# Node tiles widened from 125 to 128 rows with a zero-padded last tile, and the first loads split over two DMA queues

A Trainium2 kernel in raw Bass, reviewed for correctness before it was run.

## The reference

~~~python
import numpy as np
import jax
import jax.numpy as jnp
def _softmax(x, axis=-1):
    return jax.nn.softmax(x, axis=axis)
def _gelu(x):
    return jax.nn.gelu(x, approximate=True)
def _silu(x):
    return jax.nn.silu(x)
def _sigmoid(x):
    return jax.nn.sigmoid(x)
def _layernorm(x, axis=-1, eps=1e-05):
    m = jnp.mean(x, axis=axis, keepdims=True)
    v = jnp.var(x, axis=axis, keepdims=True)
    return (x - m) / jnp.sqrt(v + eps)
def _scatter_add(tgt, idx, src, axis=0):
    return tgt.at[idx].add(src)
def _segment_sum(src, seg, n):
    return jax.ops.segment_sum(src, seg, n)
kernel_name = 'mk_gnn_resnorm_d1_gnn_r8_fbd0d4'
def setup_inputs(seed: int=0):
    np.random.seed(seed)
    _w = jnp.asarray
    def _rec_inputs():
        import jax
        import jax.numpy as jnp
        _gk = jax.random.key(seed)
        x = -0.0002117 + 1 * jax.random.normal(jax.random.fold_in(_gk, 1), (1250, 1024), jnp.float32)
        src = jax.random.randint(jax.random.fold_in(_gk, 2), (40000,), 0, 1250, jnp.int32)
        dst = jnp.minimum((1250 * jax.random.uniform(jax.random.fold_in(_gk, 3), (40000,)) ** 2.0).astype(jnp.int32), 9999)
        _o = jnp.argsort(dst, stable=True)
        src = src[_o]
        dst = dst[_o]
        return (x, src, dst)
    x, src, dst = _rec_inputs()
    def _L0_gnn_setup():
        import jax, jax.numpy as jnp
        import numpy as np
        N_NODES = 3125
        N_EDGES = 50000
        D = 1024
        def _sage_layer(h, edge_src, edge_dst, deg_inv, W_self, W_neigh, b):
            msg = h[edge_src]
            agg = jax.ops.segment_sum(msg, edge_dst, num_segments=h.shape[0])
            mean = agg * deg_inv[:, None]
            return h @ W_self + mean @ W_neigh + b
        key = jax.random.key(seed)
        ks = jax.random.split(key, 8)
        s = 1.0 / np.sqrt(D)
        return {'x': jax.random.normal(ks[0], (N_NODES, D), dtype=jnp.float32), 'edge_src': jax.random.randint(ks[1], (N_EDGES,), 0, N_NODES, dtype=jnp.int32), 'edge_dst': jax.random.randint(ks[2], (N_EDGES,), 0, N_NODES, dtype=jnp.int32), 'W_self0': jax.random.normal(ks[3], (D, D), dtype=jnp.float32) * s, 'W_neigh0': jax.random.normal(ks[4], (D, D), dtype=jnp.float32) * s, 'b0': jnp.zeros((D,), dtype=jnp.float32), 'W_self1': jax.random.normal(ks[5], (D, D), dtype=jnp.float32) * s, 'W_neigh1': jax.random.normal(ks[6], (D, D), dtype=jnp.float32) * s, 'b1': jnp.zeros((D,), dtype=jnp.float32)}
    _L0_gnn_all = _L0_gnn_setup()
    _L0_gnn_in = {k: v for k, v in _L0_gnn_all.items() if k in ('W_self0', 'W_neigh0', 'b0', 'W_self1', 'W_neigh1', 'b1')}
    del _L0_gnn_all
    return {'x': x, 'src': src, 'dst': dst, 'L0_gnn_W_self0': _L0_gnn_in['W_self0'], 'L0_gnn_W_neigh0': _L0_gnn_in['W_neigh0'], 'L0_gnn_b0': _L0_gnn_in['b0'], 'L0_gnn_W_self1': _L0_gnn_in['W_self1'], 'L0_gnn_W_neigh1': _L0_gnn_in['W_neigh1'], 'L0_gnn_b1': _L0_gnn_in['b1']}
def reference(x, src, dst, L0_gnn_W_self0, L0_gnn_W_neigh0, L0_gnn_b0, L0_gnn_W_self1, L0_gnn_W_neigh1, L0_gnn_b1):
    import jax
    import jax.numpy as jnp
    def _L0_gnn_ref(x, edge_src, edge_dst, W_self0, W_neigh0, b0, W_self1, W_neigh1, b1):
        import jax, jax.numpy as jnp
        import numpy as np
        N_NODES = 3125
        N_EDGES = 50000
        D = 1024
        def _sage_layer(h, edge_src, edge_dst, deg_inv, W_self, W_neigh, b):
            msg = h[edge_src]
            agg = jax.ops.segment_sum(msg, edge_dst, num_segments=h.shape[0])
            mean = agg * deg_inv[:, None]
            return h @ W_self + mean @ W_neigh + b
        N = x.shape[0]
        deg = jax.ops.segment_sum(jnp.ones_like(edge_dst, dtype=x.dtype), edge_dst, num_segments=N)
        deg_inv = 1.0 / jnp.maximum(deg, 1.0)
        h = jax.nn.relu(_sage_layer(x, edge_src, edge_dst, deg_inv, W_self0, W_neigh0, b0))
        out = _sage_layer(h, edge_src, edge_dst, deg_inv, W_self1, W_neigh1, b1)
        return out
    x = _layernorm(x + _L0_gnn_ref(x, src, dst, L0_gnn_W_self0, L0_gnn_W_neigh0, L0_gnn_b0, L0_gnn_W_self1, L0_gnn_W_neigh1, L0_gnn_b1), axis=-1)
    return x
_drawn_inputs = setup_inputs
def setup_inputs(seed=0):
    import zlib
    import numpy as np
    out = dict(_drawn_inputs(seed))
    spreads = {'L0_gnn_b0': (0.0, 0.1), 'L0_gnn_b1': (0.0, 0.1)}
    factors = {}
    for name, (base, spread) in spreads.items():
        noise = np.random.default_rng([zlib.crc32(name.encode()), seed]).standard_normal(out[name].shape)
        drawn = base * np.exp(spread * noise) if base else spread * noise
        out[name] = jnp.asarray(drawn.astype(out[name].dtype))
    for name, factor in factors.items():
        out[name] = (out[name] * factor).astype(out[name].dtype)
    return out
~~~

## The kernel before

This version passed the check below.

Parts that the change does not touch are left out, as marked.

~~~python
from contextlib import ExitStack
import concourse.bass as bass
from concourse import mybir
ALU = mybir.AluOpType
ACT = mybir.ActivationFunctionType
AX = mybir.AxisListType
F32 = mybir.dt.float32
F16 = mybir.dt.float16
I32 = mybir.dt.int32
U16 = mybir.dt.uint16
RMAX = bass.bass_isa.ReduceOp.max
P = 128
WIN = 24
CK = 2
GR = 2
RING = 4
HOT = 8
LOT = 8
def gnn_kernel(nc, x, src, dst, Wn0, Ws0, b0, Wn1, Ws1, b1, out):
    N, D = x.shape
    E = src.shape[0]
    TP = 125
    JT = N // TP
    KT = D // P
    HD = D // 2
    GE = CK * TP
    NG = E // GE
    NWIN = -(-N // WIN)
    NPAD = NWIN * WIN
    HN = JT * WIN
    assert N == TP * JT and D == P * KT and E == GE * NG and HD <= 512 and HN <= 512
    CH = [420, 420, N - 840]
    CO = [0, 420, 840]
    DEG = (6, 7, 2)
    SELF = (4, 5, 3)
    BLK = JT * P
    RE = GR * GE
    NR = NG // GR
    GT = NG // JT
    EARLY = HOT
    LATE = NG - EARLY - (JT - 1) * GT
    GK = GT // KT
    IT = JT // 2
    SAME = 7
    assert GT == GK * KT and GT % HOT == 0 and GT == 2 * LOT and LATE % HOT == 0 and 0 < LATE <= GT and NR * RE == E
    assert SAME * GE + 2 * (GE - 1) <= 2048 + GE
    with ExitStack() as ctx:
        def sb(name, shape, dt):
            return ctx.enter_context(nc.sbuf_tensor(name, shape, dt))
        def sem(name):
            return ctx.enter_context(nc.semaphore(name))
        xz = sb("xz", [P, 2 * JT * D], F16)
        zh = sb("zh", [P, KT + 1, 2, BLK], F16)
        wn = sb("wn", [P, KT + 1, 2, D], F16)
        ws = sb("ws", [P, KT + 1, 2, D], F16)
        A = sb("A", [P, JT, NPAD], U16)
        scratch = sb("scratch", [P, 5120], F16)
        lohot = sb("lohot", [P, HOT, CK, P], F16)
        table = sb("table", [P, 5, GR * CK, NR], F32)
        basebc = sb("basebc", [P, NG], F32)
        base_i = sb("base_i", [1, NG], I32)
        iota_lo = sb("iota_lo", [P, P], F16)
        iota_q = sb("iota_q", [P, HN], F16)
        ident = sb("ident", [P, P], F32)
        ones = sb("ones", [P, P], F32)
        ones16 = sb("ones16", [P, P], F16)
        dinvT = sb("dinvT", [P, JT], F32)
        b0c = sb("b0c", [P, KT], F32)
# ... lines 69 to 71 left out
        S = sb("S", [P, 64], F32)
        nwin_i = sb("nwin_i", [1, 2], I32)
        SG = sb("SG", [P, 2, GR], F32)
        fl = sb("fl", [P, 8], F32)
        st = sb("st", [P, 2, 12], F32)
        mv = sb("mv", [P, 2, 2], F32)
        ln = sb("ln", [P, 2, 4], F32)
        ps = ctx.enter_context(nc.psum_tensor("ps", [P, 8, 512], F32))
        xT = [xz[:, i * KT * N:(i + 1) * KT * N].rearrange("p (k n) -> p k n", k=KT) for i in range(2)]
        z1 = [xz[0:TP, i * JT * D:(i + 1) * JT * D].rearrange("p (j d) -> p j d", j=JT) for i in range(2)]
        zflat = zh[:].rearrange("p k h n -> p (k h n)")
        xraw = zflat[:, 0:2 * JT * D].bitcast(F32).rearrange("p (j d) -> p j d", j=JT)
        lo, q, hi, dcol, inside = (table[:, i] for i in range(5))
        dinvbc = table[:].rearrange("p a k g -> p (a k g)")[:, 0:N]
        AF = A[:].bitcast(F16)
        A32 = A[:].bitcast(I32)
        QH = HOT * CK * HN
        qhot = scratch[:, 0:QH].rearrange("p (s c n) -> p s c n", s=HOT, c=CK)
        stage = scratch[:, QH:QH + RING * HN].bitcast(U16).rearrange("p (s j w) -> p s j w", s=RING, j=JT)
        stage32 = scratch[:, QH:QH + RING * HN].bitcast(I32).rearrange("p (s j w) -> p s j w", s=RING, j=JT)
        pre = scratch[:, 0:2 * 3 * 420].bitcast(F32).rearrange("p (n c) -> p n c", n=3)
        h32 = scratch[:, 2 * 3 * 420:4 * 3 * 420].bitcast(F32).rearrange("p (n c) -> p n c", n=3)
        dp = scratch[0:TP, 0:2 * N].bitcast(F32).rearrange("p (j n) -> p j n", j=JT)
        eraw = xz[0:NR, 0:4 * RE].bitcast(I32).rearrange("p (t e) -> p t e", t=2)
        ef = xz[0:NR, 4 * RE:8 * RE].bitcast(F32).rearrange("p (t e) -> p t e", t=2)
        eb = xz[0:NR, 8 * RE:8 * RE + 4 * NG].bitcast(F32).rearrange("p (a g h) -> p a g h", a=2, h=GR)
        lt = xz[:, 8 * RE + 4 * NG:8 * RE + 10 * NG].bitcast(F32).rearrange("p (a g) -> p a g", a=3)
        gflag = lt[:, 2]
        unread = xz[:, 16 * D:17 * D]
        wnf = wn[:].rearrange("p k h d -> p k (h d)").bitcast(F32)
        b1bc = wnf[0:TP, 0, :]
        xres = [wnf[0:TP, 1 + i, :] for i in range(2)]
        ybuf = [wnf[0:TP, 3 + i, :] for i in range(2)]
        obuf = [wnf[0:TP, 5 + i, :] for i in range(2)]
        def raw(w, k, n=1):
            return w[:, k + 1:k + 1 + n].rearrange("p k h d -> p k (h d)").bitcast(F32)
        rounded = scratch[0:TP, 0:NPAD]
        left = scratch[0:TP, NPAD:2 * NPAD]
        rest = nc.dram_tensor("rest", [TP, JT, NPAD], F16).ap()
        slices = lohot[0:TP].rearrange("p s c n -> p (s c n)")[:, 0:2 * CH[0]].rearrange("p (i n) -> p i n", i=2)
        def bank(b, n=2):
            return ps[:, b:b + n, :].rearrange("p b c -> p (b c)")
        col = {}
        def c(name, rows=P):
            i = col.setdefault(name, len(col))
            assert i < 64, name
            return S[0:rows, i:i + 1]
        edges_in = sem("edges_in")
        x_in = [sem(f"x_in{j}") for j in range(JT)]
        wn0_in = [sem(f"wn0_in{k}") for k in range(KT // 2)]
        w_in = {n: sem(f"{n}_in") for n in ("ws0", "wn1", "ws1")}
        b0_in = sem("b0_in")
        b1_in = sem("b1_in")
        consts_ready = sem("consts_ready")
        A_zeroed = sem("A_zeroed")
# ... lines 127 to 172 left out
        o_ready = [sem(f"o_ready{h}") for h in range(2)]
        o_stored = [sem(f"o_stored{i}") for i in range(2)]
        rest_made = sem("rest_made")
        rest_step = sem("rest_step")
# ... lines 177 to 179 left out
        block = ctx.enter_context(nc.Block())
        WN = {"wn0": (wn, ws, Wn0), "ws0": (ws, ws, Ws0), "wn1": (wn, wn, Wn1), "ws1": (ws, ws, Ws1)}
        ORDER = ["x", "b0", "wn0", "ws0", "wn1", "h", "ws1"]
        SPLIT = ["wn0", "ws0", "wn1", "ws1"]
        MC = {"x": 0} | {n: JT + KT * m for m, n in enumerate(SPLIT)}
        def load_weights(eng, name):
            _, buf, dram = WN[name]
            d = dram.rearrange("(k p) d -> p k d", p=P)
            for k in range(0, KT, 2):
                landed = wn0_in[k // 2] if name == "wn0" else w_in[name]
                eng.dma_start(raw(buf, k, 2), d[:, k:k + 2, :]).then_inc(landed, 16)
        def low_part(eng, name, k):
            n = SPLIT.index(name)
            eng.wait_ge(w_high, n * KT + k + 1)
            w, wr, _ = WN[name]
            eng.scalar_tensor_tensor(w[:, bass.ds(k, 1), 1, :].rearrange("p k d -> p (k d)"),
                                     wr[:, bass.ds(k + 1, 1)].rearrange("p k h d -> p (k h d)").bitcast(F32),
                                     c("s_" + name),
                                     w[:, bass.ds(k, 1), 0, :].rearrange("p k d -> p (k d)"),
                                     ALU.mult, ALU.subtract).then_inc(w_low, 1)
        UNITS, TILES = 3, 3 + 3 * KT
        def load_slices(eng, turn, start, width):
            for j in range(JT):
                if not (isinstance(turn, int) and turn == 0 and j < 2):
                    eng.wait_ge(rest_used, JT * turn + j - 1)
                eng.dma_start(slices[:, j % 2, 0:width], rest[:, j, bass.ds(start, width)]).then_inc(rest_in[j % 2], 16)
        def slice_in(eng, turn, j):
            eng.wait_ge(rest_in[j % 2], 16 * (turn * (JT // 2) + j // 2 + 1))
            return slices[:, j % 2]
        def apart(eng):
            eng.sem_inc(passed, 1)
        @block.sync
        def _(sp):
            sp.dma_start(eraw[:, 0, :], dst.rearrange("(g e) -> g e", e=RE)).then_inc(edges_in, 16)
            sp.dma_start(eraw[:, 1, :], src.rearrange("(g e) -> g e", e=RE)).then_inc(edges_in, 16)
            for j in range(JT):
                sp.dma_start(xraw[0:TP, j, :], x[j * TP:(j + 1) * TP, :]).then_inc(x_in[j], 16)
            load_weights(sp, "wn0")
            sp.dma_start(b0c[:], b0.rearrange("(f p) -> p f", p=P), allow_slow_non_contiguous=True).then_inc(b0_in, 16)
            sp.wait_ge(w_low, KT)
            load_weights(sp, "ws0")
            sp.wait_ge(panel_ready, 2 * JT)
            load_weights(sp, "wn1")
            sp.wait_ge(table_ready, 1)
            nwin = sp.value_load(nwin_i[0:1, 0:1], min_val=1, max_val=NWIN)
            with sp.If(nwin > 1):
                for j in range(JT):
                    sp.wait_ge(rest_made, j + 1)
                    sp.dma_start(rest[:, j, :], left).then_inc(rest_stored, 16)
                sp.wait_ge(rest_stored, 16 * JT)
                for n in range(3):
                    load_slices(sp, n, CO[n], CH[n])
                with sp.Fori(0, KT) as f:
                    for n in range(3):
                        load_slices(sp, UNITS + 3 * f + n, CO[n], CH[n])
            sp.wait_ge(unit_ready, 3 * KT)
            load_weights(sp, "ws1")
            sp.wait_ge(panel_ready, 3 * JT)
            sp.dma_start(b1bc, b1.rearrange("(a d) -> a d", a=1).to_broadcast([TP, D])).then_inc(b1_in, 16)
            def load_row(i, r, first=False):
                if not first:
                    sp.wait_ge(y_part, 2 * i + r - 1)
                sp.dma_start(xres[r], x[bass.ds((2 * i + r) * TP, TP), :]).then_inc(x_again[r], 16)
            def store_row(i, r):
                for h in (1, 0):
                    half = slice(h * HD, (h + 1) * HD)
                    sp.wait_ge(o_ready[h], 2 * i + r + 1)
                    apart(sp)
                    sp.dma_start(out[bass.ds((2 * i + r) * TP, TP), half], obuf[r][:, half]).then_inc(o_stored[r], 16)
            def tile_slices(t):
                with sp.If(nwin > 1):
                    load_slices(sp, TILES + t, t * TP, TP)
            for r in range(2):
                load_row(0, r, True)
            for r in range(2):
                tile_slices(r)
            with sp.Fori(0, IT - 1) as i:
                for r in range(2):
                    load_row(i + 1, r)
                    store_row(i, r)
                    tile_slices(2 * i + 2 + r)
            for r in range(2):
                store_row(IT - 1, r)
            for r in range(2):
                sp.wait_ge(o_stored[r], 32 * IT)
        @block.gpsimd
        def _(pool):
            own = [0]
# ... lines 268 to 271 left out
            link(pool.memset(ones[:], 1.0))
            link(pool.memset(ones16[:], 1.0))
            link(pool.affine_select(out=ident[:], in_=ones[:], compare_op=ALU.is_equal, fill=0.0, base=0,
                                    pattern=[[-1, P]], channel_multiplier=1))
            link(pool.memset(mx[:], 0.0))
            pool.iota(iota_lo[:], [[1, P]], base=0, channel_multiplier=0,
                      allow_small_or_imprecise_dtypes=True).then_inc(consts_ready, 1)
            pool.iota(iota_q[:], [[1, HN]], base=0, channel_multiplier=0,
                      allow_small_or_imprecise_dtypes=True).then_inc(consts_ready, 1)
            pool.memset(A32, 0).then_inc(A_zeroed, 1)
            pool.wait_ge(table_ready, 1)
            nwin = pool.value_load(nwin_i[0:1, 0:1], min_val=1, max_val=NWIN)
            def add(s, r, first, base):
                if not first:
                    pool.wait_ge(counts_added, s)
# ... lines 287 to 290 left out
            def adds(i):
# ... lines 292 to 294 left out
                for r in range(LOT):
                    add(LOT * i + r, r % RING, isinstance(i, int) and i == 0 and r == 0, bases[r])
            def low_ws0(k, step):
                v = ws[:, bass.ds(k + 1, 1)].rearrange("p k h d -> p (k h d)").bitcast(F32)
                if step == 0:
                    pool.wait_ge(w_high, KT + k + 1)
                    pool.tensor_tensor(v, v, c("s_ws0").to_broadcast([P, 1, D]), ALU.mult).then_inc(ws0_scaled, 1)
                else:
                    pool.wait_ge(ws0_scaled, k + 1)
                    pool.tensor_tensor(ws[:, bass.ds(k, 1), 1, :].rearrange("p k d -> p (k d)"), v,
                                       ws[:, bass.ds(k, 1), 0, :].rearrange("p k d -> p (k d)"),
                                       ALU.subtract).then_inc(w_low, 1)
            def spread(n):
                pool.wait_ge(maxes_ready, n + 1)
                pool.partition_all_reduce(c("all" + ORDER[n]), c("max" + ORDER[n]), P, RMAX).then_inc(max_spread, 1)
            spread(0)
            pool.wait_ge(A_zeroed, 1)
            for i in range(EARLY // LOT):
                adds(i)
            spread(1)
            spread(2)
            with pool.Fori(EARLY // LOT, (EARLY + 3 * GT + GT // 2) // LOT) as i:
                adds(i)
            spread(3)
            for i in range((EARLY + 3 * GT + GT // 2) // LOT, (EARLY + 4 * GT) // LOT):
                adds(i)
            pool.wait_ge(scale_ready, 3)
            with pool.Fori(4, JT - 3) as t:
                for m in range(2):
                    adds(EARLY // LOT + t * (GT // LOT) + m)
                    low_ws0(t - 4, m)
            with pool.Fori(EARLY // LOT + (JT - 3) * (GT // LOT), NG // LOT) as i:
                adds(i)
            with pool.If(nwin > 1):
                with pool.Fori(1, nwin) as w:
                    with pool.Fori(0, NG // RING) as i:
                        for r in range(RING):
                            add(w * NG + RING * i + r, r, False, w * (WIN // 2))
            for n in range(4, 7):
                spread(n)
            pool.wait_ge(b1_in, 16)
            def residual(i):
                for r in range(2):
                    pool.wait_ge(x_again[r], 16 * (i + 1))
                    pool.tensor_tensor(xres[r], xres[r], b1bc, ALU.add).then_inc(xb_ready, 1)
            with pool.Fori(0, IT) as i:
                residual(i)
        @block.tensor
        def _(pe):
            pe.wait_ge(consts_ready, 2)
            for t in range(2):
                pe.wait_ge(edges_float, t + 1)
                for b in range(GR * CK):
                    ins = pe.transpose(ps[0:TP, 6 + t, b * NR:(b + 1) * NR], ef[:, t, b * TP:(b + 1) * TP],
                                       ident[0:NR, 0:NR])
                ins.then_inc(edges_turned, 1)
            pe.wait_ge(edges_diag, 1)
            pe.matmul(ps[:, 5, 0:2 * NG], ones[0:NR, :], eb.rearrange("p a g h -> p (a g h)"), start=True,
                      stop=True).then_inc(edges_spread, 1)
            def count(s, r, slot, banks):
                pe.wait_ge(onehots_made, s + 1)
                if not (isinstance(s, int) and s < banks):
                    pe.wait_ge(counts_copied, s - banks + 1)
                for k in range(CK):
                    ins = pe.matmul(ps[0:TP, 8 - banks + r, 0:HN], lohot[0:TP, slot, k, 0:TP],
                                    qhot[0:TP, slot, k, :],
                                    start=(k == 0), stop=(k == CK - 1))
                ins.then_inc(counts_ready, 1)
            for j in range(JT):
                pe.wait_ge(x_in[j], 16)
                if j == 2:
                    pe.wait_ge(table_ready, 1)
                if j >= 3:
                    pe.wait_ge(panel_out, j - 2)
                for k in range(KT):
                    b, o = divmod(k * P, 512)
                    ins = pe.transpose(ps[:, 2 * (j % 3) + b, o:o + TP], xraw[0:TP, j, k * P:(k + 1) * P],
                                       ident[0:TP, 0:TP])
                ins.then_inc(panel_ready, 1)
# ... lines 374 to 376 left out
            def panel(i, r, lhs, w, layer):
                t = 2 * i + r
                pe.wait_ge(panel_out, (1 + layer) * JT + t - 1)
                if layer == 1 and isinstance(t, int) and t == 1:
                    pe.wait_ge(pre_ready, 3 * KT)
                for k in range(KT):
# ... lines 383 to 426 left out
            def neighbour_part(f, n, with_rest):
                for j in range(JT):
                    z = [zflat[0:TP, bass.ds((2 * f + 2 + a) * BLK + j * P, P)] for a in range(2)]
                    if with_rest:
                        r = slice_in(pe, UNITS + 3 * f + n, j)
                        for a in range(2):
                            ins = pe.matmul(ps[:, n, 0:CH[n]], z[a], r[:, 0:CH[n]], start=(j == 0 and a == 0),
                                            stop=False)
                        ins.then_inc(rest_used, 1)
                    for a in range(2):
                        ins = pe.matmul(ps[:, n, 0:CH[n]], z[a], AF[0:TP, j, CO[n]:CO[n] + CH[n]],
                                        start=(j == 0 and a == 0 and not with_rest), stop=(j == JT - 1 and a == 1))
                ins.then_inc(unit_ready, 1)
            pe.wait_ge(counts_copied, nwin * NG)
            for n in range(3):
                if n == 2:
                    pe.wait_ge(panel_out, 2 * JT)
                self_part(0, n)
            def neighbours(with_rest):
                for n in range(3):
                    for j in range(JT):
                        if with_rest:
                            r = slice_in(pe, n, j)
                            pe.matmul(ps[:, DEG[n], 0:CH[n]], ones16[0:TP, :], r[:, 0:CH[n]], start=(j == 0),
                                      stop=False).then_inc(rest_used, 1)
                        ins = pe.matmul(ps[:, DEG[n], 0:CH[n]], ones16[0:TP, :], AF[0:TP, j, CO[n]:CO[n] + CH[n]],
                                        start=(j == 0 and not with_rest), stop=(j == JT - 1))
                    ins.then_inc(deg_ready, 1)
                neighbour_part(0, 0, with_rest)
                neighbour_part(0, 1, with_rest)
                pe.wait_ge(deg_read, 3)
                neighbour_part(0, 2, with_rest)
                with pe.Fori(1, KT) as f:
                    for n in range(3):
                        self_part(f, n)
                        neighbour_part(f, n, with_rest)
            pe.wait_ge(A_ready, 1)
            with pe.If(nwin > 1):
                neighbours(True)
            with pe.Else():
                neighbours(False)
            pe.wait_ge(w_low, 3 * KT)
            pe.wait_ge(pre_ready, 3 * KT - 1)
            node_tiles(lambda a, k, t: zh[:, k, a, bass.ds(t * TP, TP)], wn, 1)
            pe.wait_ge(w_low, 4 * KT)
            def tile(i, r, first, with_rest):
                t = 2 * i + r
                g = 4 * (1 - r)
                if not first:
                    pe.wait_ge(y_part, t - 1)
                elif r == 1:
                    pe.wait_ge(panel_out, 3 * JT)
                for k in range(KT):
                    for a, bs in ((0, (0, 1)), (1, (0,))):
                        for b in bs:
                            for half in range(2):
                                ins = pe.matmul(ps[0:TP, g + half, :], zh[:, k, a, bass.ds(t * TP, TP)],
                                                ws[:, k, b, half * HD:(half + 1) * HD],
                                                start=(k == 0 and a == 0 and b == 0),
                                                stop=(k == KT - 1 and a == 1))
                ins.then_inc(self_ready, 1)
                if first and r == 0:
                    pe.wait_ge(panel_out, 3 * JT)
                elif not first:
                    pe.wait_ge(y_ready, 2 * t - 2)
                if with_rest:
# ... lines 493 to 500 left out
                for half in range(2):
                    for j in range(JT):
                        for b in range(2):
                            ins = pe.matmul(ps[0:TP, g + 2 + half, :], AF[0:TP, j, bass.ds(t * TP, TP)],
                                            z1[b][:, j, half * HD:(half + 1) * HD],
                                            start=(j == 0 and b == 0 and not with_rest),
                                            stop=(j == JT - 1 and b == 1))
                    ins.then_inc(out_ready, 1)
            def tiles(with_rest):
                tile(0, 0, True, with_rest)
                tile(0, 1, True, with_rest)
                with pe.Fori(1, IT) as i:
                    for r in range(2):
                        tile(i, r, False, with_rest)
# ... lines 515 to 519 left out
        def _(act):
            def take(s, r, banks):
                act.wait_ge(counts_ready, s + 1)
                if not (isinstance(s, int) and s < RING):
                    act.wait_ge(counts_added, s - RING + 1)
                act.activation(stage[0:TP, r], ps[0:TP, 8 - banks + r % banks, 0:HN].rearrange("p (j w) -> p j w", j=JT),
                               ACT.Copy).then_inc(counts_copied, 1)
            act.wait_ge(consts_ready, 2)
            for j in range(JT):
                act.wait_ge(x_in[j], 16)
                act.activation(unread[0:TP], xraw[0:TP, j, :], ACT.Abs,
                               accum_out=mx[0:TP, j:j + 1]).then_inc(sums_done, 1)
                act.wait_ge(sums_done, j + 1)
            for s in range(4):
                take(s, s % RING, 2)
            act.wait_ge(scale_ready, 1)
            for j in range(JT):
                act.wait_ge(panel_ready, j + 1)
                act.activation(xT[0][:, :, j * TP:(j + 1) * TP],
                               bank(2 * (j % 3)).rearrange("p (k n) -> p k n", n=P)[:, :, 0:TP],
                               ACT.Copy, scale=c("s_x")).then_inc(high_ready, 1)
                for s in {0: (4, 5), 1: (6,), 2: (7,)}.get(j, ()):
                    take(s, s % RING, 2)
                for k in {1: (0,), 2: (1,), 3: (2,), 4: (3,), 5: (4,), 6: (5, 6), 7: (7,)}.get(j, ()):
                    act.wait_ge(wn0_in[k // 2], 16)
                    act.activation(wn[:, KT, 0, :], raw(ws, k).rearrange("p k d -> p (k d)"), ACT.Abs,
                                   accum_out=mx[:, MC["wn0"] + k:MC["wn0"] + k + 1]).then_inc(sums_done, 1)
                    act.wait_ge(sums_done, JT + k + 1)
            def split(name, k):
# ... lines 549 to 629 left out
            panels(4, 1)
            def finish(i, r, first):
                t = 2 * i + r
                act.wait_ge(var_ready, t + 1)
                act.activation(ln[0:TP, r, 1:2], ln[0:TP, r, 0:1], ACT.Sqrt).then_inc(std_ready, 1)
                act.wait_ge(shift_ready, t + 1)
                if not first:
                    act.wait_ge(o_stored[r], 32 * i)
                act.activation(obuf[r][:, 0:HD], ybuf[r][:, 0:HD], ACT.Identity, bias=ln[0:TP, r, 3:4],
                               scale=ln[0:TP, r, 2:3]).then_inc(o_ready[0], 1)
            finish(0, 0, True)
            finish(0, 1, True)
            with act.Fori(1, IT) as i:
                for r in range(2):
                    finish(i, r, False)
        @block.vector
        def _(dve):
            own = [0]
            def link(ins):
                own[0] += 1
                ins.then_inc(dve_step, 1)
                dve.wait_ge(dve_step, own[0])
            dve.wait_ge(edges_in, 32)
            for t in range(2):
                dve.tensor_copy(ef[:, t, :], eraw[:, t, :]).then_inc(edges_float, 1)
            dve.wait_ge(edges_float, 2)
            rows = ef[:, 0, :].rearrange("p (h e) -> p h e", h=GR)
            least, top = SG[0:NR, 0], SG[0:NR, 1]
            link(dve.tensor_reduce(least, rows, AX.X, ALU.min))
            link(dve.tensor_reduce(top, rows, AX.X, ALU.max))
            dve.wait_ge(consts_ready, 2)
            for m in range(2):
                for h in range(GR):
                    ins = dve.tensor_scalar(eb[:, m, :, h], ident[0:NR, 0:NR], SG[0:NR, m, h:h + 1], None, ALU.mult)
            ins.then_inc(edges_diag, 1)
            dve.wait_ge(edges_turned, 2)
            lov, hiv, dv = lo[0:TP], hi[0:TP], dcol[0:TP]
            srcp = ps[0:TP, 7, 0:GR * CK * NR].rearrange("p (k g) -> p k g", k=GR * CK)
            dstp = ps[0:TP, 6, 0:GR * CK * NR].rearrange("p (k g) -> p k g", k=GR * CK)
            dve.tensor_copy(dv, dstp)
            link(dve.tensor_scalar(lov, srcp, 1.0 / TP, 0.5 / TP - 0.5, ALU.mult, ALU.add))
            R = 1.5 * 2.0 ** 23
            link(dve.tensor_scalar(hiv, lov, R, -R, ALU.add, ALU.add))
            dve.scalar_tensor_tensor(lov, hiv, -float(TP), srcp, ALU.mult, ALU.add)
            link(dve.tensor_scalar(hiv, hiv, float(WIN), 1.0, ALU.mult, ALU.add))
            dve.wait_ge(edges_spread, 1)
            link(dve.tensor_copy(lt[:, 0:2].rearrange("p a g -> p (a g)"), ps[:, 5, 0:2 * NG]))
            least, top = lt[:, 0], lt[:, 1]
            base = basebc[:]
            link(dve.tensor_scalar(base, least, 0.5, -0.25, ALU.mult, ALU.add))
            dve.tensor_tensor(gflag, top, least, ALU.is_equal)
            link(dve.tensor_scalar(base, base, R, -R, ALU.add, ALU.add))
            dve.tensor_reduce(fl[:, 1:2], gflag, AX.X, ALU.add)
            link(dve.tensor_scalar(base, base, 2.0, float(NPAD - WIN), ALU.mult, ALU.min))
            link(dve.tensor_tensor(gflag, top, base, ALU.subtract))
            link(dve.tensor_reduce(fl[:, 0:1], gflag, AX.X, ALU.max))
            link(dve.tensor_tensor(gflag[:, 1:NG], top[:, 0:NG - 1], least[:, 1:NG], ALU.is_gt))
            link(dve.tensor_reduce(fl[:, 2:3], gflag[:, 1:NG], AX.X, ALU.max))
            dve.tensor_scalar(fl[:, 3:4], fl[:, 0:1], float(WIN), None, ALU.is_lt)
            link(dve.tensor_scalar(fl[:, 4:5], fl[:, 1:2], float(SAME), None, ALU.is_lt))
            link(dve.tensor_tensor(fl[:, 5:6], fl[:, 3:4], fl[:, 4:5], ALU.mult))
            link(dve.tensor_tensor(fl[:, 6:7], fl[:, 5:6], fl[:, 2:3], ALU.is_gt))
            dve.tensor_scalar(nwin_i[0:1, 0:1], fl[0:1, 6:7], -float(NWIN - 1), float(NWIN), ALU.mult, ALU.add)
            link(dve.tensor_scalar(base, base, fl[:, 6:7], None, ALU.mult))
            dve.tensor_scalar(base_i[:], basebc[0:1], 0.5, None, ALU.mult).then_inc(table_ready, 1)
            def find_q(step):
                bb = basebc[0:TP].rearrange("p (g h c) -> p h c g", h=GR, c=1).to_broadcast([TP, GR, CK, NR])
                qv = q[0:TP]
                step(dve.tensor_tensor(qv.rearrange("p (h c) g -> p h c g", h=GR),
                                       dv.rearrange("p (h c) g -> p h c g", h=GR), bb, ALU.subtract))
                step(dve.tensor_scalar(tmp, qv, 0.0, None, ALU.is_ge))
                step(dve.scalar_tensor_tensor(tmp, qv, float(WIN), tmp, ALU.is_lt, ALU.mult))
                step(dve.tensor_tensor(qv, qv, hiv, ALU.add))
                step(dve.tensor_tensor(qv, qv, tmp, ALU.mult))
                step(dve.tensor_scalar(qv, qv, -1.0, None, ALU.add))
            tmp = inside[0:TP]
            find_q(link)
            def onehots(s, r, row):
                if not (isinstance(s, int) and s < HOT):
                    dve.wait_ge(counts_ready, s - HOT + 1)
                for k in range(CK):
                    b = (r % GR) * CK + k
                    dve.tensor_scalar(lohot[0:TP, r, k, :], iota_lo[0:TP, :], lo[0:TP, b, bass.ds(row, 1)],
                                      None, ALU.is_equal)
                    ins = dve.tensor_scalar(qhot[0:TP, r, k, :], iota_q[0:TP, :], q[0:TP, b, bass.ds(row, 1)],
                                            None, ALU.is_equal)
                ins.then_inc(onehots_made, 1)
            def pow2(name, source):
                link(dve.tensor_scalar(c("t_" + name), source, 2.0 ** -40, None, ALU.max))
                link(dve.tensor_scalar(c("p_" + name).bitcast(I32), c("t_" + name).bitcast(I32), 0x7F800000, None,
                                       ALU.bitwise_and))
# ... lines 721 to 815 left out
            with dve.If(nwin > 1):
                with dve.Fori(1, nwin) as w:
                    dve.wait_ge(onehots_made, w * NG)
                    n_step = [0]
                    def step(ins):
                        n_step[0] += 1
                        ins.then_inc(win_step, 1)
# ... lines 823 to 840 left out
            mul("ca", "ca", "s_h")
            link(dve.reciprocal(c("r_ca"), c("ca")))
            link(dve.tensor_scalar(b0h[:], b0c[:], c("s_h"), None, ALU.mult))
            low(JT - 1, 1, 0)
            dve.wait_ge(counts_added, nwin * NG)
            apart(dve)
            with dve.If(nwin > 1):
# ... lines 848 to 851 left out
                    dve.wait_ge(rest_step, j + 1)
                    dve.tensor_tensor(left, A[0:TP, j, :], rounded, ALU.subtract).then_inc(rest_made, 1)
                dve.wait_ge(rest_stored, 16 * JT)
            dve.tensor_copy(AF[0:TP], A[0:TP]).then_inc(A_ready, 1)
            for n in range(3):
                dve.wait_ge(deg_ready, n + 1)
                dve.tensor_scalar(dinvbc[:, CO[n]:CO[n] + CH[n]], ps[:, DEG[n], 0:CH[n]], 1.0, c("r_ca"),
                                  ALU.max, ALU.mult).then_inc(deg_read, 1)
            dve.wait_ge(deg_read, 3)
            def hlow(f, n):
                dve.wait_ge(h_high, 3 * f + n + 1)
                dve.tensor_tensor(zflat[:, bass.ds((2 * f + 1) * BLK + CO[n], CH[n])], h32[:, n, 0:CH[n]],
                                  zflat[:, bass.ds(2 * f * BLK + CO[n], CH[n])], ALU.subtract).then_inc(h_low, 1)
                dve.tensor_reduce(hmx[:, bass.ds(3 * f + n, 1)], h32[:, n, 0:CH[n]], AX.X,
                                  ALU.max).then_inc(hmax_done, 1)
            def unit(f, n):
                v = 3 * f + n
                dve.wait_ge(unit_ready, v + 1)
                dve.tensor_tensor(pre[:, n, 0:CH[n]], ps[:, n, 0:CH[n]], dinvbc[:, CO[n]:CO[n] + CH[n]],
                                  ALU.mult).then_inc(dsum, 1)
                dve.wait_ge(dsum, v + 1)
                dve.scalar_tensor_tensor(pre[:, n, 0:CH[n]], ps[:, SELF[n], 0:CH[n]], c("cs"), pre[:, n, 0:CH[n]],
                                         ALU.mult, ALU.add).then_inc(pre_ready, 1)
            def units(f):
                for n in range(3):
                    if isinstance(f, int) and f == 0:
                        d = dinvbc[:, CO[n]:CO[n] + CH[n]]
                        link(dve.reciprocal(d, d))
                    unit(f, n)
                    if n:
                        hlow(f, n - 1)
                    elif not (isinstance(f, int) and f == 0):
                        hlow(f - 1, 2)
            units(0)
            with dve.Fori(1, 3) as f:
                units(f)
                for k in range(2):
# ... lines 889 to 892 left out
            signal(scale_ready)
            with dve.Fori(3, KT - 1) as f:
                units(f)
                for k in range(2):
# ... lines 897 to 923 left out
            low(JT - 1, 1, 1)
            def finish(i, r, first):
                t = 2 * i + r
                g = 4 * (1 - r)
# ... lines 928 to 930 left out
                if not first:
                    for h in range(2):
                        dve.wait_ge(o_ready[h], t - 1)
                dve.scalar_tensor_tensor(y, bank(g)[0:TP], c("cs1", TP), xres[r], ALU.mult, ALU.add).then_inc(y_part, 1)
                dve.wait_ge(y_part, t + 1)
                for h in range(2):
# ... lines 937 to 956 left out
                if not first:
                    dve.wait_ge(o_stored[r], 32 * i)
                apart(dve)
                dve.tensor_scalar(obuf[r][:, HD:D], y[:, HD:D], ln[0:TP, r, 2:3], ln[0:TP, r, 3:4],
# ... lines 961 to 966 left out
_INS = ["x", "src", "dst", "L0_gnn_W_neigh0", "L0_gnn_W_self0", "L0_gnn_b0", "L0_gnn_W_neigh1", "L0_gnn_W_self1",
        "L0_gnn_b1"]
def kernel(**inputs):
# ... lines 970 to 975 left out
    for name in _INS:
        a = _np.ascontiguousarray(inputs[name])
        arrays[f"in_{name}"] = a
        args.append(nc.dram_tensor(f"in_{name}", a.shape, _mybir.dt.from_np(a.dtype), kind="ExternalInput").ap())
    args.append(nc.dram_tensor("out_0", inputs["x"].shape, _mybir.dt.float32, kind="ExternalOutput").ap())
# ... lines 981 to 984 left out
~~~

## The change

The kernel moves its node tiling from ten tiles of 125 rows to ten of 128, so that transposes, matmuls and DMAs use all partitions, while edge groups keep 125 rows through the new `EP`. The 30 padding nodes are made harmless by zeroing the tail of raw `x` and the tail columns of `h`, by extending the degree row to 1280 columns, and by loading and storing only 98 rows for the last tile. The first loads of `x` and `Wn0` are also shared between the sync and scalar queues so that they are issued sooner.

~~~diff
--- before.py
+++ after.py
@@ -18,20 +18,24 @@
 LOT = 8
 def gnn_kernel(nc, x, src, dst, Wn0, Ws0, b0, Wn1, Ws1, b1, out):
     N, D = x.shape
     E = src.shape[0]
-    TP = 125
-    JT = N // TP
+    TP = 128
+    EP = 125
+    JT = -(-N // TP)
+    NP = JT * TP
+    LAST = N - (JT - 1) * TP
     KT = D // P
     HD = D // 2
-    GE = CK * TP
+    GE = CK * EP
     NG = E // GE
     NWIN = -(-N // WIN)
-    NPAD = NWIN * WIN
+    NPAD = NP
     HN = JT * WIN
-    assert N == TP * JT and D == P * KT and E == GE * NG and HD <= 512 and HN <= 512
+    assert TP == P and NWIN * WIN <= NPAD and D == P * KT and E == GE * NG and HD <= 512 and HN <= 512
     CH = [420, 420, N - 840]
     CO = [0, 420, 840]
+    CD = [420, 420, NP - 840]
     DEG = (6, 7, 2)
     SELF = (4, 5, 3)
     BLK = JT * P
     RE = GR * GE
@@ -76,23 +80,23 @@
         st = sb("st", [P, 2, 12], F32)
         mv = sb("mv", [P, 2, 2], F32)
         ln = sb("ln", [P, 2, 4], F32)
         ps = ctx.enter_context(nc.psum_tensor("ps", [P, 8, 512], F32))
-        xT = [xz[:, i * KT * N:(i + 1) * KT * N].rearrange("p (k n) -> p k n", k=KT) for i in range(2)]
+        xT = [xz[:, i * KT * NP:(i + 1) * KT * NP].rearrange("p (k n) -> p k n", k=KT) for i in range(2)]
         z1 = [xz[0:TP, i * JT * D:(i + 1) * JT * D].rearrange("p (j d) -> p j d", j=JT) for i in range(2)]
         zflat = zh[:].rearrange("p k h n -> p (k h n)")
         xraw = zflat[:, 0:2 * JT * D].bitcast(F32).rearrange("p (j d) -> p j d", j=JT)
         lo, q, hi, dcol, inside = (table[:, i] for i in range(5))
-        dinvbc = table[:].rearrange("p a k g -> p (a k g)")[:, 0:N]
+        dinvbc = table[:].rearrange("p a k g -> p (a k g)")[:, 0:NP]
         AF = A[:].bitcast(F16)
         A32 = A[:].bitcast(I32)
         QH = HOT * CK * HN
         qhot = scratch[:, 0:QH].rearrange("p (s c n) -> p s c n", s=HOT, c=CK)
         stage = scratch[:, QH:QH + RING * HN].bitcast(U16).rearrange("p (s j w) -> p s j w", s=RING, j=JT)
         stage32 = scratch[:, QH:QH + RING * HN].bitcast(I32).rearrange("p (s j w) -> p s j w", s=RING, j=JT)
         pre = scratch[:, 0:2 * 3 * 420].bitcast(F32).rearrange("p (n c) -> p n c", n=3)
         h32 = scratch[:, 2 * 3 * 420:4 * 3 * 420].bitcast(F32).rearrange("p (n c) -> p n c", n=3)
-        dp = scratch[0:TP, 0:2 * N].bitcast(F32).rearrange("p (j n) -> p j n", j=JT)
+        dp = scratch[0:TP, 0:2 * NP].bitcast(F32).rearrange("p (j n) -> p j n", j=JT)
         eraw = xz[0:NR, 0:4 * RE].bitcast(I32).rearrange("p (t e) -> p t e", t=2)
         ef = xz[0:NR, 4 * RE:8 * RE].bitcast(F32).rearrange("p (t e) -> p t e", t=2)
         eb = xz[0:NR, 8 * RE:8 * RE + 4 * NG].bitcast(F32).rearrange("p (a g h) -> p a g h", a=2, h=GR)
         lt = xz[:, 8 * RE + 4 * NG:8 * RE + 10 * NG].bitcast(F32).rearrange("p (a g) -> p a g", a=3)
@@ -107,17 +111,19 @@
             return w[:, k + 1:k + 1 + n].rearrange("p k h d -> p k (h d)").bitcast(F32)
         rounded = scratch[0:TP, 0:NPAD]
         left = scratch[0:TP, NPAD:2 * NPAD]
         rest = nc.dram_tensor("rest", [TP, JT, NPAD], F16).ap()
-        slices = lohot[0:TP].rearrange("p s c n -> p (s c n)")[:, 0:2 * CH[0]].rearrange("p (i n) -> p i n", i=2)
+        slices = lohot[0:TP].rearrange("p s c n -> p (s c n)")[:, 0:2 * CD[2]].rearrange("p (i n) -> p i n", i=2)
         def bank(b, n=2):
             return ps[:, b:b + n, :].rearrange("p b c -> p (b c)")
         col = {}
         def c(name, rows=P):
             i = col.setdefault(name, len(col))
             assert i < 64, name
             return S[0:rows, i:i + 1]
         edges_in = sem("edges_in")
+        x_tail_zero = sem("x_tail_zero")
+        h_tail_zero = sem("h_tail_zero")
         x_in = [sem(f"x_in{j}") for j in range(JT)]
         wn0_in = [sem(f"wn0_in{k}") for k in range(KT // 2)]
         w_in = {n: sem(f"{n}_in") for n in ("ws0", "wn1", "ws1")}
         b0_in = sem("b0_in")
@@ -182,11 +188,13 @@
         ORDER = ["x", "b0", "wn0", "ws0", "wn1", "h", "ws1"]
         SPLIT = ["wn0", "ws0", "wn1", "ws1"]
         MC = {"x": 0} | {n: JT + KT * m for m, n in enumerate(SPLIT)}
         def load_weights(eng, name):
+            load_pairs(eng, name, 0, 2)
+        def load_pairs(eng, name, first, step=4):
             _, buf, dram = WN[name]
             d = dram.rearrange("(k p) d -> p k d", p=P)
-            for k in range(0, KT, 2):
+            for k in range(first, KT, step):
                 landed = wn0_in[k // 2] if name == "wn0" else w_in[name]
                 eng.dma_start(raw(buf, k, 2), d[:, k:k + 2, :]).then_inc(landed, 16)
         def low_part(eng, name, k):
             n = SPLIT.index(name)
@@ -211,11 +219,11 @@
         @block.sync
         def _(sp):
             sp.dma_start(eraw[:, 0, :], dst.rearrange("(g e) -> g e", e=RE)).then_inc(edges_in, 16)
             sp.dma_start(eraw[:, 1, :], src.rearrange("(g e) -> g e", e=RE)).then_inc(edges_in, 16)
-            for j in range(JT):
-                sp.dma_start(xraw[0:TP, j, :], x[j * TP:(j + 1) * TP, :]).then_inc(x_in[j], 16)
-            load_weights(sp, "wn0")
+            for j in range(0, JT, 2):
+                sp.dma_start(xraw[:, j, :], x[j * TP:(j + 1) * TP, :]).then_inc(x_in[j], 16)
+            load_pairs(sp, "wn0", 0)
             sp.dma_start(b0c[:], b0.rearrange("(f p) -> p f", p=P), allow_slow_non_contiguous=True).then_inc(b0_in, 16)
             sp.wait_ge(w_low, KT)
             load_weights(sp, "ws0")
             sp.wait_ge(panel_ready, 2 * JT)
@@ -227,9 +235,9 @@
                     sp.wait_ge(rest_made, j + 1)
                     sp.dma_start(rest[:, j, :], left).then_inc(rest_stored, 16)
                 sp.wait_ge(rest_stored, 16 * JT)
                 for n in range(3):
-                    load_slices(sp, n, CO[n], CH[n])
+                    load_slices(sp, n, CO[n], CD[n])
                 with sp.Fori(0, KT) as f:
                     for n in range(3):
                         load_slices(sp, UNITS + 3 * f + n, CO[n], CH[n])
             sp.wait_ge(unit_ready, 3 * KT)
@@ -238,27 +246,33 @@
             sp.dma_start(b1bc, b1.rearrange("(a d) -> a d", a=1).to_broadcast([TP, D])).then_inc(b1_in, 16)
             def load_row(i, r, first=False):
                 if not first:
                     sp.wait_ge(y_part, 2 * i + r - 1)
-                sp.dma_start(xres[r], x[bass.ds((2 * i + r) * TP, TP), :]).then_inc(x_again[r], 16)
+                rows = LAST if isinstance(i, int) and 2 * i + r == JT - 1 else TP
+                sp.dma_start(xres[r][0:rows], x[bass.ds((2 * i + r) * TP, rows), :]).then_inc(x_again[r], 16)
             def store_row(i, r):
                 for h in (1, 0):
                     half = slice(h * HD, (h + 1) * HD)
                     sp.wait_ge(o_ready[h], 2 * i + r + 1)
                     apart(sp)
-                    sp.dma_start(out[bass.ds((2 * i + r) * TP, TP), half], obuf[r][:, half]).then_inc(o_stored[r], 16)
+                    rows = LAST if isinstance(i, int) and 2 * i + r == JT - 1 else TP
+                    sp.dma_start(out[bass.ds((2 * i + r) * TP, rows), half], obuf[r][0:rows, half]).then_inc(o_stored[r], 16)
             def tile_slices(t):
                 with sp.If(nwin > 1):
                     load_slices(sp, TILES + t, t * TP, TP)
             for r in range(2):
                 load_row(0, r, True)
             for r in range(2):
                 tile_slices(r)
-            with sp.Fori(0, IT - 1) as i:
+            with sp.Fori(0, IT - 2) as i:
                 for r in range(2):
                     load_row(i + 1, r)
                     store_row(i, r)
                     tile_slices(2 * i + 2 + r)
+            for r in range(2):
+                load_row(IT - 1, r)
+                store_row(IT - 2, r)
+                tile_slices(2 * IT - 2 + r)
             for r in range(2):
                 store_row(IT - 1, r)
             for r in range(2):
                 sp.wait_ge(o_stored[r], 32 * IT)
@@ -329,10 +343,13 @@
                 with pool.Fori(1, nwin) as w:
                     with pool.Fori(0, NG // RING) as i:
                         for r in range(RING):
                             add(w * NG + RING * i + r, r, False, w * (WIN // 2))
-            for n in range(4, 7):
-                spread(n)
+            spread(4)
+            pool.wait_ge(unit_ready, 3 * (KT - 1))
+            pool.memset(zh[:, 0:KT, :, N:NP], 0.0).then_inc(h_tail_zero, 1)
+            spread(5)
+            spread(6)
             pool.wait_ge(b1_in, 16)
             def residual(i):
                 for r in range(2):
                     pool.wait_ge(x_again[r], 16 * (i + 1))
@@ -344,9 +361,9 @@
             pe.wait_ge(consts_ready, 2)
             for t in range(2):
                 pe.wait_ge(edges_float, t + 1)
                 for b in range(GR * CK):
-                    ins = pe.transpose(ps[0:TP, 6 + t, b * NR:(b + 1) * NR], ef[:, t, b * TP:(b + 1) * TP],
+                    ins = pe.transpose(ps[0:EP, 6 + t, b * NR:(b + 1) * NR], ef[:, t, b * EP:(b + 1) * EP],
                                        ident[0:NR, 0:NR])
                 ins.then_inc(edges_turned, 1)
             pe.wait_ge(edges_diag, 1)
             pe.matmul(ps[:, 5, 0:2 * NG], ones[0:NR, :], eb.rearrange("p a g h -> p (a g h)"), start=True,
@@ -355,10 +372,10 @@
                 pe.wait_ge(onehots_made, s + 1)
                 if not (isinstance(s, int) and s < banks):
                     pe.wait_ge(counts_copied, s - banks + 1)
                 for k in range(CK):
-                    ins = pe.matmul(ps[0:TP, 8 - banks + r, 0:HN], lohot[0:TP, slot, k, 0:TP],
-                                    qhot[0:TP, slot, k, :],
+                    ins = pe.matmul(ps[0:TP, 8 - banks + r, 0:HN], lohot[0:EP, slot, k, :],
+                                    qhot[0:EP, slot, k, :],
                                     start=(k == 0), stop=(k == CK - 1))
                 ins.then_inc(counts_ready, 1)
             for j in range(JT):
                 pe.wait_ge(x_in[j], 16)
@@ -446,11 +463,11 @@
                 for n in range(3):
                     for j in range(JT):
                         if with_rest:
                             r = slice_in(pe, n, j)
-                            pe.matmul(ps[:, DEG[n], 0:CH[n]], ones16[0:TP, :], r[:, 0:CH[n]], start=(j == 0),
+                            pe.matmul(ps[:, DEG[n], 0:CD[n]], ones16[0:TP, :], r[:, 0:CD[n]], start=(j == 0),
                                       stop=False).then_inc(rest_used, 1)
-                        ins = pe.matmul(ps[:, DEG[n], 0:CH[n]], ones16[0:TP, :], AF[0:TP, j, CO[n]:CO[n] + CH[n]],
+                        ins = pe.matmul(ps[:, DEG[n], 0:CD[n]], ones16[0:TP, :], AF[0:TP, j, CO[n]:CO[n] + CD[n]],
                                         start=(j == 0 and not with_rest), stop=(j == JT - 1))
                     ins.then_inc(deg_ready, 1)
                 neighbour_part(0, 0, with_rest)
                 neighbour_part(0, 1, with_rest)
@@ -466,8 +483,9 @@
             with pe.Else():
                 neighbours(False)
             pe.wait_ge(w_low, 3 * KT)
             pe.wait_ge(pre_ready, 3 * KT - 1)
+            pe.wait_ge(h_tail_zero, 1)
             node_tiles(lambda a, k, t: zh[:, k, a, bass.ds(t * TP, TP)], wn, 1)
             pe.wait_ge(w_low, 4 * KT)
             def tile(i, r, first, with_rest):
                 t = 2 * i + r
@@ -523,8 +541,14 @@
                 if not (isinstance(s, int) and s < RING):
                     act.wait_ge(counts_added, s - RING + 1)
                 act.activation(stage[0:TP, r], ps[0:TP, 8 - banks + r % banks, 0:HN].rearrange("p (j w) -> p j w", j=JT),
                                ACT.Copy).then_inc(counts_copied, 1)
+            for j in range(1, JT, 2):
+                rows = min(TP, N - j * TP)
+                if rows < TP:
+                    act.wait_ge(x_tail_zero, 1)
+                act.dma_start(xraw[0:rows, j, :], x[j * TP:j * TP + rows, :]).then_inc(x_in[j], 16)
+            load_pairs(act, "wn0", 2)
             act.wait_ge(consts_ready, 2)
             for j in range(JT):
                 act.wait_ge(x_in[j], 16)
                 act.activation(unread[0:TP], xraw[0:TP, j, :], ACT.Abs,
@@ -648,8 +672,9 @@
             def link(ins):
                 own[0] += 1
                 ins.then_inc(dve_step, 1)
                 dve.wait_ge(dve_step, own[0])
+            dve.memset(xraw[96:P, JT - 1, :], 0.0).then_inc(x_tail_zero, 1)
             dve.wait_ge(edges_in, 32)
             for t in range(2):
                 dve.tensor_copy(ef[:, t, :], eraw[:, t, :]).then_inc(edges_float, 1)
             dve.wait_ge(edges_float, 2)
@@ -662,11 +687,11 @@
                 for h in range(GR):
                     ins = dve.tensor_scalar(eb[:, m, :, h], ident[0:NR, 0:NR], SG[0:NR, m, h:h + 1], None, ALU.mult)
             ins.then_inc(edges_diag, 1)
             dve.wait_ge(edges_turned, 2)
-            lov, hiv, dv = lo[0:TP], hi[0:TP], dcol[0:TP]
-            srcp = ps[0:TP, 7, 0:GR * CK * NR].rearrange("p (k g) -> p k g", k=GR * CK)
-            dstp = ps[0:TP, 6, 0:GR * CK * NR].rearrange("p (k g) -> p k g", k=GR * CK)
+            lov, hiv, dv = lo[0:EP], hi[0:EP], dcol[0:EP]
+            srcp = ps[0:EP, 7, 0:GR * CK * NR].rearrange("p (k g) -> p k g", k=GR * CK)
+            dstp = ps[0:EP, 6, 0:GR * CK * NR].rearrange("p (k g) -> p k g", k=GR * CK)
             dve.tensor_copy(dv, dstp)
             link(dve.tensor_scalar(lov, srcp, 1.0 / TP, 0.5 / TP - 0.5, ALU.mult, ALU.add))
             R = 1.5 * 2.0 ** 23
             link(dve.tensor_scalar(hiv, lov, R, -R, ALU.add, ALU.add))
@@ -692,27 +717,27 @@
             dve.tensor_scalar(nwin_i[0:1, 0:1], fl[0:1, 6:7], -float(NWIN - 1), float(NWIN), ALU.mult, ALU.add)
             link(dve.tensor_scalar(base, base, fl[:, 6:7], None, ALU.mult))
             dve.tensor_scalar(base_i[:], basebc[0:1], 0.5, None, ALU.mult).then_inc(table_ready, 1)
             def find_q(step):
-                bb = basebc[0:TP].rearrange("p (g h c) -> p h c g", h=GR, c=1).to_broadcast([TP, GR, CK, NR])
-                qv = q[0:TP]
+                bb = basebc[0:EP].rearrange("p (g h c) -> p h c g", h=GR, c=1).to_broadcast([EP, GR, CK, NR])
+                qv = q[0:EP]
                 step(dve.tensor_tensor(qv.rearrange("p (h c) g -> p h c g", h=GR),
                                        dv.rearrange("p (h c) g -> p h c g", h=GR), bb, ALU.subtract))
                 step(dve.tensor_scalar(tmp, qv, 0.0, None, ALU.is_ge))
                 step(dve.scalar_tensor_tensor(tmp, qv, float(WIN), tmp, ALU.is_lt, ALU.mult))
                 step(dve.tensor_tensor(qv, qv, hiv, ALU.add))
                 step(dve.tensor_tensor(qv, qv, tmp, ALU.mult))
                 step(dve.tensor_scalar(qv, qv, -1.0, None, ALU.add))
-            tmp = inside[0:TP]
+            tmp = inside[0:EP]
             find_q(link)
             def onehots(s, r, row):
                 if not (isinstance(s, int) and s < HOT):
                     dve.wait_ge(counts_ready, s - HOT + 1)
                 for k in range(CK):
                     b = (r % GR) * CK + k
-                    dve.tensor_scalar(lohot[0:TP, r, k, :], iota_lo[0:TP, :], lo[0:TP, b, bass.ds(row, 1)],
+                    dve.tensor_scalar(lohot[0:EP, r, k, :], iota_lo[0:EP, :], lo[0:EP, b, bass.ds(row, 1)],
                                       None, ALU.is_equal)
-                    ins = dve.tensor_scalar(qhot[0:TP, r, k, :], iota_q[0:TP, :], q[0:TP, b, bass.ds(row, 1)],
+                    ins = dve.tensor_scalar(qhot[0:EP, r, k, :], iota_q[0:EP, :], q[0:EP, b, bass.ds(row, 1)],
                                             None, ALU.is_equal)
                 ins.then_inc(onehots_made, 1)
             def pow2(name, source):
                 link(dve.tensor_scalar(c("t_" + name), source, 2.0 ** -40, None, ALU.max))
@@ -854,9 +879,9 @@
                 dve.wait_ge(rest_stored, 16 * JT)
             dve.tensor_copy(AF[0:TP], A[0:TP]).then_inc(A_ready, 1)
             for n in range(3):
                 dve.wait_ge(deg_ready, n + 1)
-                dve.tensor_scalar(dinvbc[:, CO[n]:CO[n] + CH[n]], ps[:, DEG[n], 0:CH[n]], 1.0, c("r_ca"),
+                dve.tensor_scalar(dinvbc[:, CO[n]:CO[n] + CD[n]], ps[:, DEG[n], 0:CD[n]], 1.0, c("r_ca"),
                                   ALU.max, ALU.mult).then_inc(deg_read, 1)
             dve.wait_ge(deg_read, 3)
             def hlow(f, n):
                 dve.wait_ge(h_high, 3 * f + n + 1)
@@ -874,9 +899,9 @@
                                          ALU.mult, ALU.add).then_inc(pre_ready, 1)
             def units(f):
                 for n in range(3):
                     if isinstance(f, int) and f == 0:
-                        d = dinvbc[:, CO[n]:CO[n] + CH[n]]
+                        d = dinvbc[:, CO[n]:CO[n] + CD[n]]
                         link(dve.reciprocal(d, d))
                     unit(f, n)
                     if n:
                         hlow(f, n - 1)
~~~

## The check

The check is the build for the chip, then a run in the instruction-level simulator with its race detector on. The run must end, and the outputs must be finite and agree with the reference within bounds. The ways it can end:

A. it passes
B. a data race: two accesses to the same memory (SBUF, PSUM or DRAM) that nothing orders, a PSUM bank conflict among them
C. a semaphore race: a wait that different increments can meet, or an increment or clear that is not ordered with a wait and can change what the wait sees
D. deadlock or hang: instructions wait on each other for ever, whether the build finds the cycle, the simulator stops, or the run times out
E. NaN or inf turns up in an output or on the way
F. wrong values: finite, but they differ from the reference by more than the check allows
G. a read of memory that was never written or still holds another tile's data, or an access out of bounds
H. the build refuses the kernel: no space, an operand or instruction that the hardware rules do not allow, or a check of the builder such as low-precision accumulation
I. the chip stops the program with an error

## The review, before the run

**Sizes.** `N`=1250 gives `JT`=10, `NP`=`NPAD`=1280, `LAST`=98. `GE`=250, `NG`=160, `NR`=80 and `HN`=240 do not change, and neither do the loop counts built on `JT`. The new assert holds, since 53·24=1272 ≤ 1280. `xT` takes 2·8·1280=20480 elements, exactly `xz`. `dinvbc` takes 1280 of the 1600 floats in `table`. `A` grows by 160 bytes per partition. The visible tensors come to about 211 kB, under the about 208 KiB (about 212,800 bytes) usable.

**Tail of `x`.** DVE runs `dve.memset(xraw[96:P, JT-1, :], 0.0)`. ACT waits on `x_tail_zero` and then loads rows 0..97, so rows 96 and 97 are written in order. Readers wait on `x_in[9]`, which follows both. Every `x_in[j]` and every `wn0_in` still gets exactly one DMA: SP takes even j and k=0,4, ACT takes odd j and k=2,6.

**Tail of `h`.** Pool writes `zh[:, 0:KT, :, N:NP]` after `unit_ready` ≥ 21. By then `neighbour_part` has finished f=0..6, whose `z` blocks are k=1..7. The f=7 part still reads k=8, which the memset does not touch. The `h` writes stop at column 1250. PE waits on `h_tail_zero` before layer 1. The wait sits before `spread(5)`, which needs all units anyway, and after `spread(4)`, so no cycle appears.

**Edge tables.** With `TP`=128, (src+0.5)/128−0.5 is exact and never a tie, so `hi` is the floor and `lo` lies in 0..127. The one-hots are written on 125 rows. The count matmul contracts the same 125 rows into 128 output rows. No unwritten row of `lohot` or `qhot` is read there.

**Windows.** The base is at most 1248 for any real dst. In the fallback, 52·24+24=1272 fits. `A` is fully zeroed, so columns 1250..1279 stay 0.

**Degrees.** The third chunk is 440 columns, inside one bank. Degree 0 is raised to 1, so the reciprocals are finite. `dp` reads all 1280 columns, and all are written through `CD`. `slices` was widened to 440 to match.

**Overlays in `xz`.** `xT[0]` covers `ef`, `eb` and `lt` at shifted offsets. For example, k=4, j=0 lands on 5120..5247, inside `lt[:,1]`. ACT writes it only after `scale_ready`, which DVE raises after `table_ready`. DVE had already waited for PE's `edges_turned` and `edges_spread`.

**Output loop.** The SP loop now runs i=0..2 and the fourth trip is peeled. Loads 8 and 9 wait for `y_part` ≥ 7 and ≥ 8, as before. Stores cover tiles 0..9 once, with 32 per tile on `o_stored`, 160 in total for each r.

For tile 9, rows 98..127 of `xres[1]` keep tile 7's x+b1, and Pool adds b1 again. The result is finite and never stored. The Trainium skill's GPSIMD Engine Reference says that consecutive Pool instructions are not a barrier between cores. Here the path `xb_ready`, DVE, `y_part`, SP, DMA, `x_again` orders the two, and each core also stays in its own rows. LayerNorm sees nonzero variance there.

**Least trusted place.** `dp` now ends at scratch element 2560, while `h32` starts at 2520. Its first 20 floats of n=0 are therefore overwritten, where formerly `dp` stopped at 2500. The `dp` code is not shown. It already overlapped all three `pre` slices, so it must follow ACT's last read of `pre` for f=7, n=2. In the visible order `hlow(7, 0)` precedes that point, and its `h_high` wait proves that ACT is done with `h32` n=0. DVE's own reads come earlier in its queue and end in an increment of `hmax_done`; a wait on it in the lines left out would cover them. This looks safe.

**Other hidden lines.** Unshown uses of `TP` would have to assume 125 to break, and the shown ones scale. PSUM banks do not move, and both new semaphores have a single increment.

Chances: A 0.86, B 0.05, C 0.01, D 0.01, E 0.01, F 0.02, G 0.02, H 0.02, I 0.00.

Forecast: A.

## The result

The version passed the check. It also gave the right result on a Trainium2 chip.

## Which parts matter

Each of these was run through the same check:

- the change without its part at lines 231 to 261 (from `load_slices(sp, n, CO[n], CH[n])`) of the kernel before: was refused by the build ("IndexError: For AP AP { tensor: Py(0x7f26f98c1300), offset: Int(0), ap: BoxedI64Pairs([[1024, 1250], [1, 1024]]), const_val: None, runtime_checks: RuntimeChecks(None), dep_tracking_offset: None }, index DynSlice(start=RuntimeValue(val=BinaryOp(left=RuntimeValue(val=BinaryOp(left=RuntimeValue(val=BinaryOp(left=RuntimeValue(val=BinaryOp(left=RuntimeValue(val=RegisterHandles(handles=(RegisterHandle(name="SP_SP___fori_356_i_snap_360", engine=SP),)), min_val=0, max_val=3, guaranteed_mod_val=0, out_of_modulus=1), right=RuntimeValue(val=1, min_val=1, max_val=1,")
- the change without its part at lines 470 to 668 (from `node_tiles(lambda a, k, t: zh[:, k, a, bass.ds(t * TP, TP)], wn, 1)`) of the kernel before: was refused by the build ("AssertionError: tensor_tensor partition size mismatch: AP[0] has 125 partitions, AP[1] has 128 partitions /   line 998, in kernel: gnn_kernel(nc, *args) /   line 662, in gnn_kernel: @block.vector")

## Why

Three things carry the change: row counts that agree wherever tiles and edge columns meet, finite padding, and output addresses that stop at row 1250.

**Last tile in DRAM.** `x` and `out` have 1250 rows, and ten tiles of 128 cover 1280. The SP loop now ends at `with sp.Fori(0, IT - 2) as i:`. The last trip is peeled, so `i` is the Python integer 4 and `rows = LAST if isinstance(i, int) and 2 * i + r == JT - 1 else TP` gives 98 for tile 9.

The run without this part was refused with an `IndexError` on the pattern `[[1024, 1250], [1, 1024]]`, for a loop value with `max_val=3`. With four trips, `load_row(i + 1, 1)` starts at 9·128=1152 and ends at 1280. That run decides that the peeling or an equivalent is needed. The counts survive: loads of tiles 8 and 9 wait for `y_part` 7 and 8, and `o_stored` reaches 32·5=160 per row buffer.

**Edges stay at 125.** `EP` replaces `TP` wherever a partition is an edge. The second partial run dropped the lines from the node-tile wait up to `dstp`, and the build refused it: "tensor_tensor partition size mismatch: AP[0] has 125 partitions, AP[1] has 128 partitions". This fits `find_q`, where `qv` had 125 rows while `dv = dcol[0:TP]` still had 128. That refusal came at build time, so it says nothing about the two tail semaphores, the `x` tail memset or the split loads in the same part.

**Tail of `x`.** `dve.memset(xraw[96:P, JT - 1, :], 0.0)` covers rows 96 to 127. ACT issues the 98-row load only after `act.wait_ge(x_tail_zero, 1)`, so rows 96 and 97 end with real data. Readers wait on `x_in[9]`, which follows both writes. Without the wait, the memset could overwrite those two rows. Without the memset, rows 98 to 127 would be read unwritten (both not run).

**Tail of `h`.** `zh` holds `z` for block f at index f+1 and `h` for block f at index f. Pool waits for `unit_ready` 21, which is f=6, n=2. Indices 1 to 7 are then fully read as `z`, and the memset stops before index 8. PE reads the tail as `h` only after `pe.wait_ge(h_tail_zero, 1)`. A smaller wait would let the memset erase `z` columns still in use (not run).

**Width of `A`.** Tile 9 reads columns 1152 to 1279, so `NPAD` must be at least 1280, which `NPAD = NP` gives. The old 1272 would end eight columns short (not run). `CD` gives the third degree chunk 440 columns, so `dinvbc` is written over all 1280.

**Padding rows of the output.** In tile 9, rows 98 to 127 of `xres[1]` keep older finite values. They pass through the norm and are never stored.

**Not settled.** The code that uses `dp` is left out. `dp` now reaches scratch element 2560, past the start of `h32` at 2520. The pass shows that this did no harm in the runs made. No run shown reports whether the `nwin > 1` branch, with its widened `slices`, was executed. The drawn `dst` is sorted and spans about 16 nodes per 250 edges even at its sparsest, under `WIN`, which points to `nwin` = 1 but does not settle it.

## On a chip

This version also gave the right result on a Trainium2 chip, so what stays open is other timings and other inputs, such as edges that force the `nwin > 1` branch. The Trainium skill's DMA: Bandwidth & Descriptors page says that DMAs from different issuing engines interleave on the same 16 DMA engines, so the split loads rest on `x_in`, `wn0_in` and `x_tail_zero`, not on queue order. That the chip run covered the fallback branch is shown by nothing.

## The review in hindsight

The forecast of A was right. The deciding step was following both padded tails to their readers with numbers: "By then `neighbour_part` has finished f=0..6, whose `z` blocks are k=1..7. The f=7 part still reads k=8, which the memset does not touch." The same care closed rows 96 and 97 of `x` and the peeled output trip.

The review also named `dp` running into `h32` as the least trusted place and gave an ordering argument through `h_high`. The result agrees with it, though the lines that would prove it are left out.

The review treated the peeled trip as a matter of semaphore counts. It did not say that the build bounds a register-indexed slice by the loop's largest value, which is what the first partial run showed. That does not affect the forecast.

## What to carry to other kernels

When a tile size stops dividing the data, work out the last dynamic slice at the loop variable's maximum: the build refused a 128-row slice that would have ended at 1280 in a 1250-row tensor. When one constant served two meanings, such as node rows and edge rows, split it at every operand: with the lines from `lov` to `dstp` left on `TP`, the build met a 125 against 128 partition mismatch. Leftovers whose operands agree with each other would not show up as such a mismatch. For a DMA that overwrites part of a region an engine has just filled, look for a semaphore wait on the issuing engine, because the instruction streams of different engines are not ordered with each other.
